# A change to a kernel

A Trainium2 kernel in raw Bass. Each change is traced through the code before it is run; then its result is given, and at the end why.

## The inputs

From the reference program:

~~~python
kernel_name = 'mk_audio_tower_d1_tok_audfeat512_r4_81dd2d'
~~~

The reference program's inputs, by name, type and shape:

~~~text
x: float32 [32, 125, 24]
L0_tok_W: float32 [128, 120]
L0_tok_b: float32 [128]
L0_tok_gamma: float32 [128]
L0_tok_beta: float32 [128]
L0_attn_Wq: float32 [128, 128]
L0_attn_bq: float32 [128]
L0_attn_Wk: float32 [128, 128]
L0_attn_bk: float32 [128]
L0_attn_Wv: float32 [128, 128]
L0_attn_bv: float32 [128]
L0_attn_Wo: float32 [128, 128]
L0_attn_bo: float32 [128]
L0_ffn_gate_w: float32 [16, 128]
L0_ffn_re_w1: float32 [16, 128, 512]
L0_ffn_re_b1: float32 [16, 512]
L0_ffn_re_w2: float32 [16, 512, 128]
L0_ffn_re_b2: float32 [16, 128]
L0_ffn_se_w1: float32 [2, 128, 512]
L0_ffn_se_b1: float32 [2, 512]
L0_ffn_se_w2: float32 [2, 512, 128]
L0_ffn_se_b2: float32 [2, 128]
~~~

## The kernel

This version passes the check below. Parts that the changes do not touch are left out, as marked.

~~~python
from contextlib import ExitStack
import concourse.bass as bass
from concourse import mybir
P = 128
F32 = mybir.dt.float32
ALU = mybir.AluOpType
ACT = mybir.ActivationFunctionType
# ... lines 8 to 15 stand in the diff
        out[name] = (at, at + width)
        at += width
    return out, at
def count(n, most):
    if isinstance(n, int):
        return None if n <= 0 else min(n, most)
    return n
def build(nc, xT, tok_w, columns, wide, rows, re_w1, re_w2, se_w1, se_w2, re_b2, se_b2, re_b1, out):
    D, B, T = xT.shape
    CTX = tok_w.shape[0] // D
    S = T - CTX + 1
    C = tok_w.shape[1]
    H, DH = 8, 16
    HP = 2 * DH
    G = H * HP // P
    E, _, F = re_w1.shape
    SH = se_w1.shape[0]
    EX = E + SH
    FB = F // P
    K = 4
    CB = 4
    NCH = B // CB
    CW = CB * S
    N = B * S
# ... lines 40 to 45 stand in the diff
    col_at, col_n = spans(COLUMNS)
    wide_at, wide_n = spans(WIDE)
    row_at, row_n = spans(ROWS)
    with ExitStack() as ctx:
        def sb(name, shape):
            return ctx.enter_context(nc.sbuf_tensor(name, shape, F32))
        def sem(name):
            return ctx.enter_context(nc.semaphore(name))
        cols_sb = sb("cols_sb", [P, col_n])
        wide_sb = sb("wide_sb", [P, wide_n])
        rows_sb = sb("rows_sb", [1, row_n])
        tokw_sb = sb("tokw_sb", [CTX * D, C])
        w_all = sb("w_all", [P, E, WE])
        w1_sb = sb("w1_sb", [P, SH, F])
        w2_sb = sb("w2_sb", [P, SH, FB, C])
        b2_sb = sb("b2_sb", [EX, C])
        xt_all = sb("xt_all", [P, B, S])
        store = sb("store", [P, B * C])
        hid_t = store[:, 0:B * S].rearrange("p (b s) -> p b s", b=B)
        x2_all = store[0:S, :].rearrange("p (b c) -> p b c", b=B)
        y_all = sb("y_all", [S, B, C])
# ... lines 67 to 82 left out
        w_t = sb("w_t", [P, 4, WE])
        w_flat = w_t[:, :, :].rearrange("p n w -> p (n w)")
        prob = w_flat[0:S, 0:16 * S].rearrange("s (p h n t) -> s p h n t", p=2, h=2, n=4)
        prob_t = w_flat[0:S, 16 * S:32 * S].rearrange("s (p h n t) -> s p h n t", p=2, h=2, n=4)
        hg_t = sb("hg_t", [P, 4, FB, TS])
        k_t = hg_t[:, :, :, :].rearrange("p n f t -> p (n f t)")[:, 0:4 * G * S].rearrange("p (n g s) -> p n g s", n=4, g=G)
        q_sb = sb("q_sb", [S, 2, H, DH])
        kden = sb("kden", [S, 2, H])
# ... lines 91 to 97 stand in the diff
        orec = sb("orec", [S, 2, H])
        onorm = sb("onorm", [S, 2, H, DH])
# ... lines 100 to 102 left out
        BE = B * E
        pick = w_flat[0:S, 0:K * BE].rearrange("s (k b e) -> s k b e", k=K, b=B)
        logits, left, hit = (w_flat[0:S, (K + n) * BE:(K + n + 1) * BE].rearrange("s (b e) -> s b e", b=B)
                             for n in range(3))
        h_flat = hg_t[:, :, :, :].rearrange("p n f t -> p (n f t)")
        chosen = h_flat[0:S, 0:BE].rearrange("s (b e) -> s b e", b=B)
        upto = h_flat[0:S, BE:3 * BE].rearrange("s (n b e) -> s n b e", n=2, b=B)
        top = sb("top", [S, K, B])
        first = sb("first", [S, B])
        zsum = sb("zsum", [S, B])
        zrec = sb("zrec", [S, B])
        gate_v = sb("gate_v", [S, K, B])
        comb = sb("comb", [S, B, EX])
# ... lines 116 to 122 stand in the diff
        tile_at = sb("tile_at", [S, E])
# ... lines 124 to 139 stand in the diff
        wqv = wide_sb[:, wide_at["wqv"][0]:wide_at["wqv"][1]]
        wo = wide_sb[:, wide_at["wo"][0]:wide_at["wo"][1]]
        gate_w = wide_sb[:, wide_at["gate"][0]:wide_at["gate"][1]]
        head_of = wide_sb[:, wide_at["head_of"][0]:wide_at["head_of"][1]].rearrange("p (g h) -> p g h", g=G)
        rank = wide_sb[0:S, wide_at["rank"][0]:wide_at["rank"][1]]
# ... lines 145 to 151 stand in the diff
        def column(name, n=0):
            at = col_at[name][0] + n
            return cols_sb[:, at:at + 1]
        ps = ctx.enter_context(nc.psum_tensor("ps", [P, 8, 512], F32))
# ... lines 156 to 159 left out
        w_in = sem("w_in")
# ... lines 161 to 218 left out
        x2t_kept = sem("x2t_kept")
        lg_psum = sem("lg_psum")
        lg_sb = sem("lg_sb")
# ... lines 222 to 224 left out
        cb_sb = sem("cb_sb")
        cbt_psum = sem("cbt_psum")
# ... lines 227 to 241 stand in the diff
        up_psum = sem("up_psum")
# ... lines 243 to 256 stand in the diff
                eng.wait_ge(s, n * per if per != 1 else n)
        def slots(eng, slot):
            lo = 4
            hi = B - 4
# ... lines 261 to 269 left out
        def pairs(eng, step, lag, lo):
            for i in range(lo):
                step(i, i % 2)
            with eng.Fori(lo, B - 1, 2) as i:
                for u in range(2):
# ... lines 275 to 290 stand in the diff
        @block.sync
        def _(sp):
            for i in range(CTX):
                sp.dma_start(xt_all[i * D:(i + 1) * D, :, :], xT[:, :, i:i + S]).then_inc(frames_in, 16)
            sp.dma_start(wide_sb[:, :], wide).then_inc(params_in, 16)
            sp.dma_start(rows_sb[:, :], rows).then_inc(params_in, 16)
            for e in range(0, E, 4):
                sp.dma_start(w_all[:, e:e + 4, 0:F], re_w1[e:e + 4].rearrange("e h f -> h e f")).then_inc(w_in, 16)
                for c in range(FB):
                    sp.dma_start(w_all[:, e:e + 4, F + FB + c * C:F + FB + (c + 1) * C],
                                 re_w2[e:e + 4, c * P:(c + 1) * P].rearrange("e p h -> p e h")).then_inc(w_in, 16)
            sp.dma_start(w_all[:, :, F:F + FB], re_b1).then_inc(w_in, 16)
            sp.dma_start(w1_sb[:, :, :], se_w1.rearrange("e h f -> h e f")).then_inc(w_in, 16)
            sp.dma_start(w2_sb[:, :, :, :].rearrange("p e c h -> p (e c) h"),
# ... lines 305 to 339 stand in the diff
        W_ALL = 16 * (E // 4 * (1 + FB) + 1 + 4)
        @block.gpsimd
        def _(pool):
            nc.gpsimd.memset(qpad[:, :, :, :], 0.0).then_inc(pads_zero, 1)
            nc.gpsimd.memset(v_pad[:, :, :, :], 0.0).then_inc(pads_zero, 1)
# ... lines 345 to 351 stand in the diff
            pairs(pool, keep_h2, 0, 0)
            def step(b, p):
                pool.wait_ge(x2_sb, b + 1)
                nc.gpsimd.tensor_copy(x2_all[:, b, :], x2[:, p, :]).then_inc(x2_kept, 1)
# ... lines 356 to 377 stand in the diff
            pe.wait_ge(tokw_in, 32)
            def tok_chunk(c, p):
# ... lines 380 to 388 left out
            def turn_y(b, p):
                pe.wait_ge(yt_sb, b + 1)
                after(pe, st_step, b - 1)
                nc.tensor.transpose(ps[0:S, 2 + p, 0:C], yt[:, p, :], ident).then_inc(y_psum, 1)
# ... lines 393 to 396 left out
            def slot(i, r):
# ... lines 398 to 478 left out
                if lives(i + 2):
# ... lines 480 to 482 left out
                    for g in range(G):
                        mm = nc.tensor.transpose(ps[:, M0, g * S:(g + 1) * S],
# ... lines 485 to 500 left out
            def gate_step(b, p):
# ... lines 502 to 505 left out
                if lives(b - 1):
                    pe.wait_ge(x2t_sb, b)
                    after(pe, lg_sb, b - 2)
# ... lines 509 to 519 stand in the diff
                    after(pe, cbt_sb, b - 1)
                    nc.tensor.transpose(ps[0:EX, 4 + p, 0:S], comb_b[:, p, :], ident_s).then_inc(cbt_psum, 1)
                if lives(b - 1):
                    pe.wait_ge(cbt_sb, b)
                    after(pe, b2_added, b - 2)
# ... lines 525 to 586 stand in the diff
            act.dma_start(cols_sb[:, :], columns).then_inc(tokw_in, 16)
            act.wait_ge(tokw_in, 32)
            with act.Fori(0, NCH - 1, 2) as c0:
                for u in range(2):
                    c = c0 + u
                    act.wait_ge(tok_psum, c + 1)
                    nc.scalar.activation(hid_t[:, bass.ts(c, CB), :].rearrange("p b s -> p (b s)"), ps[:, u, 0:CW],
                                         ACT.Relu, bias=column("tok_b")).then_inc(tok_sb, 1)
            act.wait_ge(bn_var, 1)
            nc.scalar.activation(bn_t[:, 1:2], bn_t[:, 0:1], ACT.Sqrt).then_inc(bn_std, 1)
            def keep_y(b, p):
                act.wait_ge(y_psum, b + 1)
                nc.scalar.copy(y_all[:, b, :], ps[0:S, 2 + p, 0:C]).then_inc(y_sb, 1)
# ... lines 600 to 605 left out
            def slot(i, r):
# ... lines 607 to 657 left out
            def keep_x2t(b, p):
                act.wait_ge(x2t_psum, b + 1)
                after(act, lg_psum, b - 1)
# ... lines 661 to 699 stand in the diff
            dve.wait_ge(tokw_in, 32)
            for c in range(NCH):
# ... lines 702 to 704 left out
            dve.wait_ge(tok_stats, NCH)
            v.bn_aggr(bn_mv[:, :], bn_st[:, :, :]).then_inc(bn_step, 1)
            dve.wait_ge(bn_step, 1)
            v.tensor_scalar(bn_t[:, 0:1], bn_mv[:, 1:2], BN_EPS, None, ALU.add).then_inc(bn_var, 1)
# ... lines 709 to 711 left out
            v.tensor_tensor(bn_t[:, 2:3], bn_t[:, 2:3], column("tok_gamma"), ALU.mult).then_inc(bn_step, 1)
            dve.wait_ge(bn_step, 3)
            v.scalar_tensor_tensor(bn_t[:, 3:4], bn_mv[:, 0:1], bn_t[:, 2:3], column("tok_beta"),
                                   ALU.mult, ALU.subtract).then_inc(bn_step, 1)
# ... lines 716 to 825 left out
            def gate_step(b, p):
                if lives(b):
                    after(dve, x2t_psum, b - 1)
                    after(dve, x2_kept, b - 1)
                    v.tensor_scalar(x2[:, p, :], y_all[:, b, :], mean2[:, bass.ds(b, 1)], rstd2[:, bass.ds(b, 1)],
                                    ALU.subtract, ALU.mult).then_inc(x2_sb, 1)
                if lives(b - 2):
                    dve.wait_ge(lg_psum, b - 1)
                    v.tensor_copy(logits[:, b - 2, :], ps[0:S, 2 + p, 0:E]).then_inc(lg_sb, 1)
            pairs(dve, gate_step, 2, 4)
            dve.wait_ge(lg_sb, B)
            steps = [0]
            def then(ins):
                steps[0] += 1
# ... lines 840 to 880 stand in the diff
                then(v.tensor_tensor(hit[:, :, :], left[:, :, :], top[:, k, :].unsqueeze(2).broadcast_to(wide3),
# ... lines 882 to 886 left out
                then(v.scalar_tensor_tensor(left[:, :, :], pick[:, k, :, :], -3.0e38, left[:, :, :],
                                            ALU.mult, ALU.add))
# ... lines 889 to 894 stand in the diff
                            ALU.subtract).then_inc(g_diff, 1)
# ... lines 896 to 901 left out
            v.tensor_tensor(gate_v[:, :, :], gate_v[:, :, :], first[:, :].unsqueeze(1).broadcast_to([S, K, B]),
                            ALU.subtract).then_inc(g_diff, 1)
# ... lines 904 to 908 left out
            for k in range(K):
                dst = comb[:, :, 0:E] if k == 0 else hit[:, :, :]
# ... lines 911 to 917 stand in the diff
                    v.tensor_copy(comb_b[:, p, :], comb[:, b, :]).then_inc(cb_sb, 1)
                if lives(b - 2):
                    d = b - 2
                    dve.wait_ge(b2_psum, d + 1)
# ... lines 922 to 969 stand in the diff
    from concourse import mybir as mb
    from concourse.bass_utils import run_bass_kernel_spmd
    a = {k: np.asarray(v) for k, v in inputs.items()}
    H, DH = 8, 16
    C = a["L0_tok_W"].shape[0]
    E, _, F = a["L0_ffn_re_w1"].shape
    B, T, D = a["x"].shape
    f32 = np.float32
    def padded_heads(w):
# ... lines 979 to 984 stand in the diff
    b1 = a["L0_ffn_se_b1"].reshape(-1, P).T
    re_b1 = a["L0_ffn_re_b1"].reshape(E, F // P, P).transpose(2, 0, 1)
    columns = np.concatenate([a["L0_tok_b"][:, None], a["L0_tok_gamma"][:, None], a["L0_tok_beta"][:, None],
                              padded_heads(a["L0_attn_bk"]).reshape(2, P).T, b1, a["L0_attn_bv"][:, None]], axis=1)
    wide = np.concatenate([padded_heads(a["L0_attn_Wk"].T), a["L0_attn_Wq"].T, a["L0_attn_Wv"].T, a["L0_attn_Wo"].T,
                           a["L0_ffn_gate_w"].T, np.eye(P, dtype=f32),
                           head_of.transpose(1, 0, 2).reshape(P, 2 * H),
# ... lines 992 to 1007 stand in the diff
~~~

## The check

Each version is built for the chip and then run in the instruction-level simulator with its race detector on. The run must end, and the outputs must be finite and agree with the reference within bounds. A version can fail by a data race, a semaphore race, a deadlock, NaN or inf, wrong values, a read of memory that it has not written, or a refusal by the build. The simulator fills memory that was never written with NaN and refuses most reads of bytes that still belong to an earlier tile. The race detector takes semaphore waits and drains, with what follows from them, as order. Queue order serves between TensorE's matmuls and transposes, except in the row-tile case below; on another engine it does not order a compute instruction's write after an earlier compute instruction's read, whatever the distance. It also counts as data races, when nothing orders them, two engines on one PSUM bank and 32-partition quadrant, reads included; two matmuls from different row tiles of one tiling mode into one bank and quadrant; and two Pool instructions in which different Q7 cores both read or both write the same 16 partitions, the cores being counted from each operand's start partition. A wait on an engine's compute instruction covers its earlier compute instructions. Most reads of SBUF or PSUM bytes last written under another tensor's name are refused, padding included.

## Change 1, to the kernel above

~~~diff
--- before.py
+++ after.py
@@ -8,8 +8,9 @@
 AX = mybir.AxisListType
 COLUMNS = [("tok_b", 1), ("tok_gamma", 1), ("tok_beta", 1), ("bk", 2), ("b1", 8), ("bv", 1)]
 WIDE = [("wk", 256), ("wqv", 256), ("wo", 128), ("gate", 16), ("ident", 128), ("head_of", 16), ("rank", 16),
-        ("before", 128), ("every", 128), ("before_e", 256), ("bq", 128)]
-ROWS = [("bo", 128), ("ones", 128), ("tile_no", 136)]
+        ("before", 128), ("every", 128), ("before_e", 256), ("bq", 128), ("numbers", 136), ("item_no", 128),
+        ("spare_no", 136)]
+ROWS = [("bo", 128), ("ones", 128)]
 def spans(groups):
     at, out = 0, {}
     for name, width in groups:
@@ -40,6 +41,8 @@
     TS = P
     NT = (K * N + E * (TS - 1)) // TS
     WE = F + FB + FB * C
+    U = 8
+    PRE = 4
     MAGIC = 12582912.0
     BN_EPS = LN_EPS = 1e-5
     ATT_EPS = 1e-6
@@ -91,7 +94,8 @@
         krec = sb("krec", [S, 2, H])
         qpad = sb("qpad", [S, 2, H, HP])
         q_t = sb("q_t", [P, 2, G, S])
-        v_pad = sb("v_pad", [S, 4, H, HP])
+        pad_v = sb("pad_v", [P, 4 * H * HP])
+        v_pad = pad_v[0:S, :].rearrange("s (n h d) -> s n h d", n=4, h=H)
         o_pad = sb("o_pad", [P, 2, G, S])
         bo_v = sb("bo_v", [1, C])
         smax = sb("smax", [S, 2, 2, 4])
@@ -116,7 +120,6 @@
         comb_b = sb("comb_b", [S, 2, EX])
         comb_t = sb("comb_t", [EX, 2, S])
         act_t = sb("act_t", [P, 2, FB, CW])
-        zeros = sb("zeros", [P, 4 * C])
         total = sb("total", [S, E])
         tiles_of = sb("tiles_of", [S, E])
         tile_pairs = sb("tile_pairs", [S, E, E])
@@ -124,16 +127,23 @@
         tile_end = sb("tile_end", [S, E])
         slot_at = sb("slot_at", [S, E])
         slot_f = sb("slot_f", [S, K, B])
-        slot_u = ctx.enter_context(nc.sbuf_tensor("slot_u", [S, K, B], mybir.dt.uint32))
+        slot_tile = sb("slot_tile", [S, K, B])
+        slot_row = sb("slot_row", [S, K, B])
         tile_e = sb("tile_e", [1, NT])
         tile_u = ctx.enter_context(nc.sbuf_tensor("tile_u", [1, NT], mybir.dt.int32))
-        xg = sb("xg", [P, 4, C])
+        item_of = sb("item_of", [P, NT])
+        token_of = sb("token_of", [P, NT])
+        item_u = ctx.enter_context(nc.sbuf_tensor("item_u", [P, NT], mybir.dt.uint32))
+        token_u = ctx.enter_context(nc.sbuf_tensor("token_u", [P, NT], mybir.dt.uint32))
+        row_hot = h_flat[0:S, 0:4 * TS].rearrange("s (n r) -> s n r", n=4)
+        tile_hot = h_flat[0:S, 4 * TS:4 * TS + 4 * NT].rearrange("s (n t) -> s n t", n=4)
+        xg = sb("xg", [P, U, C])
         xg_t = sb("xg_t", [P, 4, TS])
-        yg = sb("yg", [P, 4, C])
-        back = act_t[0:S, :, :, :].rearrange("s u f w -> s (u f w)")[:, 0:4 * K * C]\
-            .rearrange("s (n k c) -> s n k c", n=4, k=K)
-        slots_x = nc.dram_tensor("slots_x", [NT * TS, C], F32, kind="Internal").ap()
-        slots_y = nc.dram_tensor("slots_y", [NT * TS, C], F32, kind="Internal").ap()
+        yg = pad_v[:, 0:U * C].rearrange("p (n c) -> p n c", n=U)
+        shared = x2_all
+        back = w_flat[0:S, 0:8 * K * C].rearrange("s (n b k c) -> s n b k c", n=4, b=2, k=K)
+        tokens = nc.dram_tensor("tokens", [N, C], F32, kind="Internal").ap()
+        results = nc.dram_tensor("results", [1 + K * N + NT * TS, C], F32, kind="Internal").ap()
         ident = wide_sb[:, wide_at["ident"][0]:wide_at["ident"][1]]
         ident_s = ident[0:S, 0:S]
         wk = wide_sb[:, wide_at["wk"][0]:wide_at["wk"][1]].rearrange("p (g c) -> p g c", g=G)
@@ -145,7 +155,9 @@
         before = wide_sb[0:S, wide_at["before"][0]:wide_at["before"][0] + S]
         every = wide_sb[0:S, wide_at["every"][0]:wide_at["every"][0] + S]
         before_e = wide_sb[0:S, wide_at["before_e"][0]:wide_at["before_e"][1]].rearrange("p (e f) -> p e f", e=E)
-        tile_no = rows_sb[0:1, row_at["tile_no"][0]:row_at["tile_no"][1]]
+        numbers = wide_sb[:, wide_at["numbers"][0]:wide_at["numbers"][1]]
+        item_no = wide_sb[0:S, wide_at["item_no"][0]:wide_at["item_no"][1]]
+        spare_no = wide_sb[:, wide_at["spare_no"][0]:wide_at["spare_no"][1]]
         bq = wide_sb[0:S, wide_at["bq"][0]:wide_at["bq"][1]]
         bo = rows_sb[0:1, row_at["bo"][0]:row_at["bo"][1]]
         ones = rows_sb[0:1, row_at["ones"][0]:row_at["ones"][0] + S]
@@ -227,15 +239,15 @@
         cbt_sb = sem("cbt_sb")
         b2_psum = sem("b2_psum")
         b2_added = sem("b2_added")
-        zero_sb = sem("zero_sb")
-        zero_out = sem("zero_out")
         x2_kept = sem("x2_kept")
         chosen_ok = sem("chosen_ok")
         ranks_psum = sem("ranks_psum")
-        slots_ok = sem("slots_ok")
+        tokens_out = sem("tokens_out")
+        hot_sb = sem("hot_sb")
+        items_psum = sem("items_psum")
+        items_ok = sem("items_ok")
         tiles_ok = sem("tiles_ok")
-        scattered = sem("scattered")
-        xg_in = [sem(f"xg_in{n}") for n in range(4)]
+        xg_in = [sem(f"xg_in{n}") for n in range(U)]
         w_t_sb = sem("w_t_sb")
         xg_psum = sem("xg_psum")
         xg_sb = sem("xg_sb")
@@ -243,14 +255,15 @@
         up_sb = sem("up_sb")
         down_psum = sem("down_psum")
         yg_sb = sem("yg_sb")
-        yg_out = [sem(f"yg_out{n}") for n in range(4)]
+        yg_out = [sem(f"yg_out{n}") for n in range(U)]
         back_in = [sem(f"back_in{n}") for n in range(4)]
         part = sem("part")
+        routed_added = sem("routed_added")
         y_done = sem("y_done")
         f1_psum = sem("f1_psum")
         f1_sb = sem("f1_sb")
         f2_psum = sem("f2_psum")
-        f2_added = sem("f2_added")
+        shared_sb = sem("shared_sb")
         def after(eng, s, n, most=B, per=1):
             n = count(n, most)
             if n is not None:
@@ -275,16 +288,26 @@
                     step(i + u, u)
             for i in range(B, B + lag):
                 step(i, i % 2)
+        def items(eng, step):
+            for n in range(4):
+                step(n, n)
+            with eng.Fori(4, K * B - 4 - 3, 4) as n:
+                for u in range(4):
+                    step(n + u, u)
+            for n in range(K * B - 4, K * B):
+                step(n, n % 4)
         def slots_of_tiles(eng, slot):
-            lo = 4
-            hi = lo + (NT - 2 - lo) // 4 * 4
+            lo = U
+            hi = lo + (NT - 2 - lo) // U * U
             for i in range(-2, lo):
-                slot(i, i % 4)
-            with eng.Fori(lo, hi - 3, 4) as i:
-                for u in range(4):
+                slot(i, i % U)
+            with eng.Fori(lo, hi - (U - 1), U) as i:
+                for u in range(U):
                     slot(i + u, u)
             for i in range(hi, NT):
-                slot(i, i % 4)
+                slot(i, i % U)
+        def rounds(t, r, first):
+            return 16 * (t // U + first) if isinstance(t, int) else t * (16 // U) + (16 * first - 16 // U * r)
         def has(t):
             return not isinstance(t, int) or 0 <= t < NT
         block = ctx.enter_context(nc.Block())
@@ -305,35 +328,23 @@
                          se_w2.rearrange("e (c p) h -> p (e c) h", p=P)).then_inc(w_in, 16)
             sp.dma_start(b2_sb[0:E, :], re_b2).then_inc(w_in, 16)
             sp.dma_start(b2_sb[E:EX, :], se_b2).then_inc(w_in, 16)
-            sp.wait_ge(zero_sb, 1)
-            per = NT * TS * C // P
-            sp.dma_start(slots_x.rearrange("(p n) c -> p (n c)", p=P).rearrange("p (r w) -> p r w", w=4 * C),
-                         zeros[:, :].unsqueeze(1).broadcast_to([P, per // (4 * C), 4 * C])).then_inc(zero_out, 16)
-            sp.wait_ge(scattered, 16 * K * B)
-            def load(t, r):
-                after(sp, xg_psum, t - 3, NT)
-                sp.dma_start(xg[:, r, :], slots_x[bass.ts(t, TS), :]).then_inc(xg_in[r], 16)
-            def save(t, r):
-                sp.wait_ge(yg_sb, t + 1)
-                sp.dma_start(slots_y[bass.ts(t, TS), :], yg[:, r, :]).then_inc(yg_out[r], 16)
-            def slot(i, r):
-                if has(i + 4) or i < 0:
-                    if isinstance(i, int) and i == -2:
-                        for t in range(2):
-                            load(t, t)
-                    load(i + 4, r)
-                if has(i):
-                    save(i, r)
-            lo, hi = 4, 4 + (NT - 4 - 4) // 4 * 4
-            for i in range(-2, lo):
-                slot(i, i % 4)
-            with sp.Fori(lo, hi - 3, 4) as i:
+            with sp.Fori(0, NCH) as c:
+                sp.wait_ge(x2_kept, c * CB + CB)
+                sp.dma_start(tokens.rearrange("(b s) c -> s b c", s=S)[:, bass.ts(c, CB), :],
+                             x2_all[:, bass.ts(c, CB), :]).then_inc(tokens_out, 16)
+            for r in range(U):
+                sp.wait_ge(yg_out[r], 16 * ((NT - r + U - 1) // U))
+            items_y = results[1:1 + K * N, :].rearrange("(b s k) c -> s b k c", s=S, k=K)
+            def fetch(m, r):
+                after(sp, routed_added, 2 * m - 6)
+                sp.dma_start(back[:, r, :, :, :], items_y[:, bass.ds(2 * m, 2), :, :]).then_inc(back_in[r], 16)
+            for m in range(4):
+                fetch(m, m)
+            with sp.Fori(4, B // 2 - 3, 4) as m:
                 for u in range(4):
-                    slot(i + u, u)
-            for i in range(hi, NT):
-                slot(i, i % 4)
+                    fetch(m + u, u)
             with sp.Fori(0, NCH) as c:
-                sp.wait_ge(y_done, c * CB + CB)
+                sp.wait_ge(y_done, c + 1)
                 sp.dma_start(out.rearrange("b t c -> t b c")[:, bass.ts(c, CB), :],
                              y_all[:, bass.ts(c, CB), :]).then_inc(stored, 16)
             sp.wait_ge(stored, 16 * NCH)
@@ -345,7 +356,6 @@
             pool.wait_ge(pads_zero, 2)
             nc.gpsimd.memset(v_pad[:, :, :, DH:DH + 1], 1.0).then_inc(pads_zero, 1)
             nc.gpsimd.memset(comb[:, :, :], 1.0 / SH).then_inc(pads_zero, 1)
-            nc.gpsimd.memset(zeros[:, :], 0.0).then_inc(zero_sb, 1)
             def keep_h2(b, p):
                 pool.wait_ge(h2_sb, b + 1)
                 nc.gpsimd.tensor_copy(y_all[:, b, :], h2[:, p, :]).then_inc(h2_kept, 1)
@@ -356,22 +366,24 @@
                 pool.wait_ge(x2t_sb, b + 1)
                 nc.gpsimd.tensor_copy(xt_all[:, b, :], x2t[:, p, :]).then_inc(x2t_kept, 1)
             pairs(pool, step, 0, 0)
-            pool.wait_ge(x2_kept, B)
-            pool.wait_ge(zero_out, 16)
-            pool.wait_ge(slots_ok, 1)
-            for b in range(B):
-                for k in range(K):
-                    pool.indirect_dma_start(slots_x, bass.IndirectOffsetOnAxis(ap=slot_u[:, k, b:b + 1], axis=0),
-                                            x2_all[:, b, :], None).then_inc(scattered, 16)
-            for r in range(4):
-                pool.wait_ge(yg_out[r], 16 * ((NT - r + 3) // 4))
-            for b in range(B):
-                if b >= 4:
-                    pool.wait_ge(y_done, b - 3)
-                for k in range(K):
-                    pool.indirect_dma_start(back[:, b % 4, k, :], None, slots_y,
-                                            bass.IndirectOffsetOnAxis(ap=slot_u[:, k, b:b + 1], axis=0))\
-                        .then_inc(back_in[b % 4], 16)
+            pool.wait_ge(tokens_out, 16 * NCH)
+            pool.wait_ge(items_ok, 2)
+            def load(t):
+                if t >= U:
+                    pool.wait_ge(xg_psum, t - U + 1)
+                pool.indirect_dma_start(xg[:, t % U, :], None, tokens,
+                                        bass.IndirectOffsetOnAxis(ap=token_u[:, t:t + 1], axis=0))\
+                    .then_inc(xg_in[t % U], 16)
+            def save(t):
+                pool.wait_ge(yg_sb, t + 1)
+                pool.indirect_dma_start(results, bass.IndirectOffsetOnAxis(ap=item_u[:, t:t + 1], axis=0),
+                                        yg[:, t % U, :], None).then_inc(yg_out[t % U], 16)
+            for t in range(U):
+                load(t)
+            for t in range(NT):
+                save(t)
+                if t + U < NT:
+                    load(t + U)
         @block.tensor
         def _(pe):
             pe.wait_ge(frames_in, 16 * CTX)
@@ -509,11 +521,63 @@
                     nc.tensor.matmul(ps[0:S, 3 - p, 0:E], x2t[:, 1 - p, :], gate_w,
                                      start=True, stop=True).then_inc(lg_psum, 1)
             pairs(pe, gate_step, 1, 4)
+            pe.wait_ge(w_in, W_ALL)
+            pe.wait_ge(x2t_kept, B)
+            def chunk(c):
+                for e in range(SH):
+                    for fb in range(FB):
+                        after(pe, f1_sb, c * (SH * FB) + (e * FB + fb - FB + 1), 10 ** 6)
+                        nc.tensor.matmul(ps[:, fb, 0:CW], w1_sb[:, e, fb * P:(fb + 1) * P],
+                                         xt_all[:, bass.ts(c, CB), :], start=True, stop=True).then_inc(f1_psum, 1)
+                after(pe, shared_sb, c, 10 ** 6)
+                for s in range(CB):
+                    for e in range(SH):
+                        if s == 0:
+                            pe.wait_ge(f1_sb, c * (SH * FB) + (e + 1) * FB)
+                        for fb in range(FB):
+                            mm = nc.tensor.matmul(ps[0:S, 4, s * C:(s + 1) * C], act_t[:, e, fb, s * S:(s + 1) * S],
+                                                  w2_sb[:, e, fb, :], start=(e == 0 and fb == 0),
+                                                  stop=(e == SH - 1 and fb == FB - 1))
+                mm.then_inc(f2_psum, 1)
+            chunk(0)
+            chunk(1)
             pe.wait_ge(chosen_ok, 1)
             flat = chosen[:, :, :].rearrange("s b e -> s (b e)")
             nc.tensor.matmul(ps[0:S, 6, 0:B * E], before, flat, start=True, stop=True).then_inc(ranks_psum, 1)
             nc.tensor.matmul(ps[0:S, 7, 0:B * E], every, flat, start=True, stop=True).then_inc(ranks_psum, 1)
-            pe.wait_ge(w_in, W_ALL)
+            chunk(2)
+            def item_step(n, p):
+                pe.wait_ge(hot_sb, 2 * n + 2)
+                start = isinstance(n, int) and n == 0
+                stop = isinstance(n, int) and n == K * B - 1
+                nc.tensor.matmul(ps[:, 5, 0:NT], row_hot[:, p, :], tile_hot[:, p, :],
+                                 start=start, stop=stop).then_inc(items_psum, 1)
+            items(pe, item_step)
+            chunk(3)
+            def slot(i, r):
+                if has(i + 2):
+                    t, q = i + 2, (r + 2) % U
+                    pe.wait_ge(xg_in[q], rounds(t, q, 1))
+                    after(pe, xg_sb, t - 1, NT)
+                    nc.tensor.transpose(ps[:, q % 2, 0:TS], xg[:, q, :], ident).then_inc(xg_psum, 1)
+                if has(i + 1):
+                    t, q = i + 1, (r + 1) % U
+                    pe.wait_ge(xg_sb, t + 1)
+                    pe.wait_ge(w_t_sb, t + 1)
+                    after(pe, up_sb, (t - 1), NT)
+                    for fb in range(FB):
+                        mm = nc.tensor.matmul(ps[:, 2 + q % 2, fb * TS:(fb + 1) * TS], w_t[:, q % 4, fb * P:(fb + 1) * P],
+                                              xg_t[:, q % 4, :], start=True, stop=True)
+                    mm.then_inc(up_psum, 1)
+                if has(i):
+                    pe.wait_ge(up_sb, i + 1)
+                    after(pe, yg_sb, i - 1, NT)
+                    for fb in range(FB):
+                        at = F + FB + fb * C
+                        mm = nc.tensor.matmul(ps[:, 4 + r % 2, 0:C], hg_t[:, r % 4, fb, :], w_t[:, r % 4, at:at + C],
+                                              start=(fb == 0), stop=(fb == FB - 1))
+                    mm.then_inc(down_psum, 1)
+            slots_of_tiles(pe, slot)
             def bias_step(b, p):
                 if lives(b):
                     pe.wait_ge(cb_sb, b + 1)
@@ -525,62 +589,8 @@
                     nc.tensor.matmul(ps[0:S, 7 - p, 0:C], comb_t[:, 1 - p, :], b2_sb[:, :],
                                      start=True, stop=True).then_inc(b2_psum, 1)
             pairs(pe, bias_step, 1, 4)
-            pe.wait_ge(x2t_kept, B)
-            pe.wait_ge(b2_added, B)
-            def up(c, e, n):
-                for fb in range(FB):
-                    if fb == 0:
-                        pass
-                    v = count(n * FB + fb + 1 - FB, 10 ** 6)
-                    if v is not None:
-                        pe.wait_ge(f1_sb, v)
-                    nc.tensor.matmul(ps[:, fb, 0:CW], w1_sb[:, e, fb * P:(fb + 1) * P],
-                                     xt_all[:, bass.ts(c, CB), :], start=True, stop=True).then_inc(f1_psum, 1)
-            def down(n, e):
-                pe.wait_ge(f1_sb, n * FB + FB)
-                v = count((n - 1) * CB, 10 ** 6)
-                if v is not None:
-                    pe.wait_ge(f2_added, v)
-                for s in range(CB):
-                    for fb in range(FB):
-                        mm = nc.tensor.matmul(ps[0:S, 4 + e % 2, s * C:(s + 1) * C],
-                                              act_t[:, e % 2, fb, s * S:(s + 1) * S], w2_sb[:, e, fb, :],
-                                              start=(fb == 0), stop=(fb == FB - 1))
-                    mm.then_inc(f2_psum, 1)
-            def chunk(c):
-                up(c, 0, c * SH)
-                for e in range(SH):
-                    if e + 1 < SH:
-                        up(c, e + 1, c * SH + e + 1)
-                    down(c * SH + e, e)
-            chunk(0)
-            with pe.Fori(1, NCH) as c:
+            for c in range(PRE, NCH):
                 chunk(c)
-            pe.wait_ge(f2_added, NCH * SH * CB)
-            def slot(i, r):
-                if has(i + 2):
-                    t, q = i + 2, (r + 2) % 4
-                    pe.wait_ge(xg_in[q], 16 * (t // 4 + 1) if isinstance(t, int) else t * 4 + (16 - 4 * q))
-                    after(pe, xg_sb, t - 1, NT)
-                    nc.tensor.transpose(ps[:, q % 2, 0:TS], xg[:, q, :], ident).then_inc(xg_psum, 1)
-                if has(i + 1):
-                    t, q = i + 1, (r + 1) % 4
-                    pe.wait_ge(xg_sb, t + 1)
-                    pe.wait_ge(w_t_sb, t + 1)
-                    after(pe, up_sb, (t - 1), NT)
-                    for fb in range(FB):
-                        mm = nc.tensor.matmul(ps[:, 2 + q % 2, fb * TS:(fb + 1) * TS], w_t[:, q, fb * P:(fb + 1) * P],
-                                              xg_t[:, q, :], start=True, stop=True)
-                    mm.then_inc(up_psum, 1)
-                if has(i):
-                    pe.wait_ge(up_sb, i + 1)
-                    after(pe, yg_sb, i - 1, NT)
-                    for fb in range(FB):
-                        at = F + FB + fb * C
-                        mm = nc.tensor.matmul(ps[:, 4 + r % 2, 0:C], hg_t[:, r, fb, :], w_t[:, r, at:at + C],
-                                              start=(fb == 0), stop=(fb == FB - 1))
-                    mm.then_inc(down_psum, 1)
-            slots_of_tiles(pe, slot)
         @block.scalar
         def _(act):
             act.dma_start(tokw_sb[:, :], tok_w).then_inc(tokw_in, 16)
@@ -661,39 +671,41 @@
                 after(act, x2t_kept, b - 1)
                 nc.scalar.copy(x2t[:, p, :], ps[:, p, 0:S]).then_inc(x2t_sb, 1)
             pairs(act, keep_x2t, 0, 2)
+            def chunk(c):
+                for e in range(SH):
+                    after(act, f2_psum, c, 10 ** 6)
+                    for fb in range(FB):
+                        act.wait_ge(f1_psum, c * (SH * FB) + (e * FB + fb + 1))
+                        nc.scalar.activation(act_t[:, e, fb, :], ps[:, fb, 0:CW], ACT.Gelu,
+                                             bias=column("b1", e * FB + fb)).then_inc(f1_sb, 1)
+                act.wait_ge(f2_psum, c + 1)
+                nc.scalar.activation(shared[:, c * CB:(c + 1) * CB, :].rearrange("s b c -> s (b c)"),
+                                     ps[0:S, 4, 0:CB * C], ACT.Copy, scale=1.0 / SH).then_inc(shared_sb, 1)
+            act.wait_ge(tokens_out, 16 * NCH)
+            for c in range(PRE):
+                chunk(c)
             act.wait_ge(g_diff, 2)
             nc.scalar.activation(left[:, :, :], left[:, :, :], ACT.Exp).then_inc(g_exp, 1)
             nc.scalar.activation(gate_v[:, :, :], gate_v[:, :, :], ACT.Exp).then_inc(g_exp, 1)
             act.wait_ge(g_diff, 3)
             nc.scalar.activation(gate_v[:, :, :], gate_v[:, :, :], ACT.Exp).then_inc(g_exp, 1)
+            def slot(i, r):
+                if has(i + 1):
+                    t, q = i + 1, (r + 1) % U
+                    act.wait_ge(up_psum, t + 1)
+                    after(act, down_psum, t - 3, NT)
+                    for fb in range(FB):
+                        g = nc.scalar.activation(hg_t[:, q % 4, fb, :], ps[:, 2 + q % 2, fb * TS:(fb + 1) * TS], ACT.Gelu,
+                                                 bias=w_t[:, q % 4, F + fb:F + fb + 1])
+                    g.then_inc(up_sb, 1)
+            slots_of_tiles(act, slot)
             def keep_comb_t(b, p):
                 act.wait_ge(cbt_psum, b + 1)
                 after(act, b2_psum, b - 1)
                 nc.scalar.copy(comb_t[:, p, :], ps[0:EX, 4 + p, 0:S]).then_inc(cbt_sb, 1)
             pairs(act, keep_comb_t, 0, 2)
-            def chunk(c):
-                for e in range(SH):
-                    n = c * SH + e
-                    v = count((n - 1) * CB, 10 ** 6)
-                    if v is not None:
-                        act.wait_ge(f2_psum, v)
-                    for fb in range(FB):
-                        act.wait_ge(f1_psum, n * FB + fb + 1)
-                        nc.scalar.activation(act_t[:, e % 2, fb, :], ps[:, fb, 0:CW], ACT.Gelu,
-                                             bias=column("b1", e * FB + fb)).then_inc(f1_sb, 1)
-            chunk(0)
-            with act.Fori(1, NCH) as c:
+            for c in range(PRE, NCH):
                 chunk(c)
-            def slot(i, r):
-                if has(i + 1):
-                    t, q = i + 1, (r + 1) % 4
-                    act.wait_ge(up_psum, t + 1)
-                    after(act, down_psum, t - 3, NT)
-                    for fb in range(FB):
-                        g = nc.scalar.activation(hg_t[:, q, fb, :], ps[:, 2 + q % 2, fb * TS:(fb + 1) * TS], ACT.Gelu,
-                                                 bias=w_t[:, q, F + fb:F + fb + 1])
-                    g.then_inc(up_sb, 1)
-            slots_of_tiles(act, slot)
         @block.vector
         def _(dve):
             v = nc.vector
@@ -840,41 +852,6 @@
                 ins.then_inc(gstep, 1)
                 dve.wait_ge(gstep, steps[0])
             wide3 = [S, B, E]
-            def slots_of_tokens():
-                dve.wait_ge(ranks_psum, 2)
-                cnt = ps[0:S, 7, 0:B * E].rearrange("s (b e) -> s b e", e=E)
-                rank_in = ps[0:S, 6, 0:B * E].rearrange("s (b e) -> s b e", e=E)
-                then(v.tensor_copy(upto[:, 0, :, :], cnt))
-                a, d = 0, 1
-                while d < B:
-                    then(v.tensor_tensor(upto[:, 1 - a, d:B, :], upto[:, a, d:B, :], upto[:, a, 0:B - d, :], ALU.add))
-                    then(v.tensor_copy(upto[:, 1 - a, 0:d, :], upto[:, a, 0:d, :]))
-                    a, d = 1 - a, 2 * d
-                then(v.tensor_scalar(total[:, :], upto[:, a, B - 1, :], 1.0 / TS, (TS - 1) / (2.0 * TS),
-                                     ALU.mult, ALU.add))
-                then(v.tensor_scalar(total[:, :], total[:, :], MAGIC, None, ALU.add))
-                then(v.tensor_scalar(tiles_of[:, :], total[:, :], MAGIC, None, ALU.subtract))
-                then(v.tensor_tensor(tile_pairs[:, :, :], before_e, tiles_of[:, :].unsqueeze(1).broadcast_to([S, E, E]),
-                                     ALU.mult))
-                then(v.tensor_reduce(tile_at[:, :], tile_pairs[:, :, :], AX.X, ALU.add))
-                then(v.tensor_tensor(tile_end[:, :], tile_at[:, :], tiles_of[:, :], ALU.add))
-                then(v.tensor_scalar(slot_at[:, :], tile_at[:, :], float(TS), None, ALU.mult))
-                o = 1 - a
-                then(v.tensor_tensor(upto[:, o, :, :], upto[:, a, :, :], cnt, ALU.subtract))
-                then(v.tensor_tensor(upto[:, o, :, :], upto[:, o, :, :], rank_in, ALU.add))
-                then(v.tensor_tensor(upto[:, o, :, :], upto[:, o, :, :],
-                                     slot_at[:, :].unsqueeze(1).broadcast_to([S, B, E]), ALU.add))
-                for k in range(K):
-                    then(v.tensor_tensor(hit[:, :, :], pick[:, k, :, :], upto[:, o, :, :], ALU.mult))
-                    then(v.tensor_reduce(slot_f[:, k, :], hit[:, :, :], AX.X, ALU.add))
-                v.tensor_copy(slot_u[:, :, :], slot_f[:, :, :]).then_inc(slots_ok, 1)
-                ended = act_t[0:1, :, :, :].rearrange("o u f w -> o (u f w)")[:, 0:NT * E]\
-                    .rearrange("o (t e) -> o t e", e=E)
-                then(v.tensor_tensor(ended, tile_end[0:1, :].unsqueeze(1).broadcast_to([1, NT, E]),
-                                     tile_no.unsqueeze(2).broadcast_to([1, NT, E]), ALU.is_le))
-                then(v.tensor_reduce(tile_e[:, :], ended, AX.X, ALU.add))
-                v.tensor_scalar(tile_u[:, :], tile_e[:, :], float(E - 1), None, ALU.min).then_inc(tiles_ok, 1)
-                dve.wait_ge(tiles_ok, 1)
             then(v.tensor_copy(left[:, :, :], logits[:, :, :]))
             for k in range(K):
                 then(v.tensor_reduce(top[:, k, :], left[:, :, :], AX.X, ALU.max))
@@ -889,6 +866,62 @@
             then(v.tensor_tensor(chosen[:, :, :], pick[:, 0, :, :], pick[:, 1, :, :], ALU.add))
             then(v.tensor_tensor(chosen[:, :, :], chosen[:, :, :], pick[:, 2, :, :], ALU.add))
             v.tensor_tensor(chosen[:, :, :], chosen[:, :, :], pick[:, 3, :, :], ALU.add).then_inc(chosen_ok, 1)
+            dve.wait_ge(ranks_psum, 2)
+            cnt = ps[0:S, 7, 0:B * E].rearrange("s (b e) -> s b e", e=E)
+            rank_in = ps[0:S, 6, 0:B * E].rearrange("s (b e) -> s b e", e=E)
+            then(v.tensor_copy(upto[:, 0, :, :], cnt))
+            a, d = 0, 1
+            while d < B:
+                then(v.tensor_tensor(upto[:, 1 - a, d:B, :], upto[:, a, d:B, :], upto[:, a, 0:B - d, :], ALU.add))
+                then(v.tensor_copy(upto[:, 1 - a, 0:d, :], upto[:, a, 0:d, :]))
+                a, d = 1 - a, 2 * d
+            then(v.tensor_scalar(total[:, :], upto[:, a, B - 1, :], 1.0 / TS, (TS - 1) / (2.0 * TS),
+                                 ALU.mult, ALU.add))
+            then(v.tensor_scalar(total[:, :], total[:, :], MAGIC, None, ALU.add))
+            then(v.tensor_scalar(tiles_of[:, :], total[:, :], MAGIC, None, ALU.subtract))
+            then(v.tensor_tensor(tile_pairs[:, :, :], before_e, tiles_of[:, :].unsqueeze(1).broadcast_to([S, E, E]),
+                                 ALU.mult))
+            then(v.tensor_reduce(tile_at[:, :], tile_pairs[:, :, :], AX.X, ALU.add))
+            then(v.tensor_tensor(tile_end[:, :], tile_at[:, :], tiles_of[:, :], ALU.add))
+            then(v.tensor_scalar(slot_at[:, :], tile_at[:, :], float(TS), None, ALU.mult))
+            o = 1 - a
+            then(v.tensor_tensor(upto[:, o, :, :], upto[:, a, :, :], cnt, ALU.subtract))
+            then(v.tensor_tensor(upto[:, o, :, :], upto[:, o, :, :], rank_in, ALU.add))
+            then(v.tensor_tensor(upto[:, o, :, :], upto[:, o, :, :],
+                                 slot_at[:, :].unsqueeze(1).broadcast_to([S, B, E]), ALU.add))
+            for k in range(K):
+                then(v.tensor_tensor(hit[:, :, :], pick[:, k, :, :], upto[:, o, :, :], ALU.mult))
+                then(v.tensor_reduce(slot_f[:, k, :], hit[:, :, :], AX.X, ALU.add))
+            then(v.tensor_scalar(slot_tile[:, :, :], slot_f[:, :, :], 1.0 / TS, -(TS - 1) / (2.0 * TS),
+                                 ALU.mult, ALU.add))
+            then(v.tensor_scalar(slot_tile[:, :, :], slot_tile[:, :, :], MAGIC, None, ALU.add))
+            then(v.tensor_scalar(slot_tile[:, :, :], slot_tile[:, :, :], MAGIC, None, ALU.subtract))
+            then(v.scalar_tensor_tensor(slot_row[:, :, :], slot_tile[:, :, :], -float(TS), slot_f[:, :, :],
+                                        ALU.mult, ALU.add))
+            row_at_n = slot_row[:, :, :].rearrange("s k b -> s (k b)")
+            tile_at_n = slot_tile[:, :, :].rearrange("s k b -> s (k b)")
+            def item_step(n, p):
+                after(dve, items_psum, n - 3, K * B)
+                v.tensor_scalar(row_hot[:, p, :], numbers[0:S, 0:TS], row_at_n[:, bass.ds(n, 1)], None,
+                                ALU.is_equal).then_inc(hot_sb, 1)
+                v.tensor_scalar(tile_hot[:, p, :], numbers[0:S, 0:NT], tile_at_n[:, bass.ds(n, 1)],
+                                item_no[:, bass.ds(n, 1)], ALU.is_equal, ALU.mult).then_inc(hot_sb, 1)
+            items(dve, item_step)
+            dve.wait_ge(items_psum, K * B)
+            found = ps[:, 5, 0:NT]
+            then(v.scalar_tensor_tensor(item_of[:, :], found, 0.0, spare_no, ALU.is_equal, ALU.mult))
+            then(v.tensor_scalar(token_of[:, :], found, 1.0 / K, -(K + 1) / (2.0 * K), ALU.mult, ALU.add))
+            then(v.tensor_tensor(item_of[:, :], item_of[:, :], found, ALU.add))
+            then(v.tensor_scalar(token_of[:, :], token_of[:, :], MAGIC, None, ALU.add))
+            then(v.tensor_scalar(token_of[:, :], token_of[:, :], MAGIC, 0.0, ALU.subtract, ALU.max))
+            v.tensor_copy(token_u[:, :], token_of[:, :]).then_inc(items_ok, 1)
+            v.tensor_copy(item_u[:, :], item_of[:, :]).then_inc(items_ok, 1)
+            ended = h_flat[0:1, 0:NT * (E - 1)].rearrange("o (t e) -> o t e", t=NT)
+            then(v.tensor_tensor(ended, tile_end[0:1, 0:E - 1].unsqueeze(1).broadcast_to([1, NT, E - 1]),
+                                 numbers[0:1, 0:NT].unsqueeze(2).broadcast_to([1, NT, E - 1]), ALU.is_le))
+            then(v.tensor_reduce(tile_e[:, :], ended, AX.X, ALU.add))
+            v.tensor_copy(tile_u[:, :], tile_e[:, :]).then_inc(tiles_ok, 1)
+            dve.wait_ge(tiles_ok, 1)
             v.tensor_tensor(left[:, :, :], logits[:, :, :], top[:, 0, :].unsqueeze(2).broadcast_to(wide3),
                             ALU.subtract).then_inc(g_diff, 1)
             v.tensor_tensor(gate_v[:, :, :], top[:, :, :], top[:, 0, :].unsqueeze(1).broadcast_to([S, K, B]),
@@ -911,7 +944,21 @@
                 then(v.tensor_tensor(dst, pick[:, k, :, :], gate_v[:, k, :].unsqueeze(2).broadcast_to(wide3), ALU.mult))
                 if k:
                     then(v.tensor_tensor(comb[:, :, 0:E], comb[:, :, 0:E], hit[:, :, :], ALU.add))
-            slots_of_tokens()
+            def slot(i, r):
+                if has(i + 2):
+                    t, q = i + 2, (r + 2) % U
+                    e = dve.value_load(tile_u[0:1, bass.ds(t, 1)], min_val=0, max_val=E - 1)
+                    after(dve, down_psum, t - 3, NT)
+                    v.tensor_copy(w_t[:, q % 4, :], w_all[:, e, :]).then_inc(w_t_sb, 1)
+                    dve.wait_ge(xg_psum, t + 1)
+                    after(dve, up_psum, t - 3, NT)
+                    v.tensor_copy(xg_t[:, q % 4, :], ps[:, q % 2, 0:TS]).then_inc(xg_sb, 1)
+                if has(i):
+                    dve.wait_ge(down_psum, i + 1)
+                    if not (isinstance(i, int) and i < U):
+                        dve.wait_ge(yg_out[r], rounds(i, r, 0))
+                    v.tensor_copy(yg[:, r, :], ps[:, 4 + r % 2, 0:C]).then_inc(yg_sb, 1)
+            slots_of_tiles(dve, slot)
             def bias_step(b, p):
                 if lives(b):
                     after(dve, cbt_psum, b - 1)
@@ -922,48 +969,25 @@
                     v.tensor_tensor(y_all[:, d, :], ps[0:S, 6 + p, 0:C], y_all[:, d, :], ALU.add).then_inc(b2_added, 1)
             pairs(dve, bias_step, 2, 4)
             dve.wait_ge(b2_added, B)
-            def chunk(c):
-                for e in range(SH):
-                    n = c * SH + e
-                    dve.wait_ge(f2_psum, n * CB + CB)
-                    if e:
-                        dve.wait_ge(f2_added, n * CB)
-                    for s in range(CB):
-                        b = c * CB + s
-                        v.scalar_tensor_tensor(y_all[:, b, :], ps[0:S, 4 + e % 2, s * C:(s + 1) * C],
-                                               1.0 / SH, y_all[:, b, :],
-                                               ALU.mult, ALU.add).then_inc(f2_added, 1)
-            chunk(0)
-            with dve.Fori(1, NCH) as c:
-                chunk(c)
-            def slot(i, r):
-                if has(i + 2):
-                    t, q = i + 2, (r + 2) % 4
-                    e = dve.value_load(tile_u[0:1, bass.ds(t, 1)], min_val=0, max_val=E - 1)
-                    after(dve, down_psum, t - 3, NT)
-                    v.tensor_copy(w_t[:, q, :], w_all[:, e, :]).then_inc(w_t_sb, 1)
-                    dve.wait_ge(xg_psum, t + 1)
-                    after(dve, up_psum, t - 3, NT)
-                    v.tensor_copy(xg_t[:, q, :], ps[:, q % 2, 0:TS]).then_inc(xg_sb, 1)
-                if has(i):
-                    dve.wait_ge(down_psum, i + 1)
-                    if not (isinstance(i, int) and i < 4):
-                        dve.wait_ge(yg_out[r], 16 * (i // 4) if isinstance(i, int) else i * 4 - 4 * r)
-                    v.tensor_copy(yg[:, r, :], ps[:, 4 + r % 2, 0:C]).then_inc(yg_sb, 1)
-            slots_of_tiles(dve, slot)
-            def combine(b, r):
-                dve.wait_ge(back_in[r], 16 * b + (64 - 16 * r))
+            def combine(b, r, half):
                 for k in range(K):
-                    ins = v.scalar_tensor_tensor(y_all[:, b, :], back[:, r, k, :], gate_v[:, k, bass.ds(b, 1)],
+                    ins = v.scalar_tensor_tensor(y_all[:, b, :], back[:, r, half, k, :], gate_v[:, k, bass.ds(b, 1)],
                                                  y_all[:, b, :], ALU.mult, ALU.add)
                     if k < K - 1:
                         ins.then_inc(part, 1)
                         dve.wait_ge(part, b * (K - 1) + (k + 1))
                     else:
-                        ins.then_inc(y_done, 1)
-            with dve.Fori(0, B - 3, 4) as b:
-                for u in range(4):
-                    combine(b + u, u)
+                        ins.then_inc(routed_added, 1)
+            with dve.Fori(0, B - 7, 8) as b:
+                for u in range(8):
+                    if u % 2 == 0:
+                        dve.wait_ge(back_in[u // 2], b * 2 + 16)
+                    combine(b + u, u // 2, u % 2)
+            dve.wait_ge(routed_added, B)
+            for c in range(NCH):
+                dve.wait_ge(shared_sb, c + 1)
+                seqs = slice(c * CB, (c + 1) * CB)
+                v.tensor_tensor(y_all[:, seqs, :], y_all[:, seqs, :], shared[:, seqs, :], ALU.add).then_inc(y_done, 1)
 def kernel(**inputs):
     import numpy as np
     import concourse.bacc as bacc
@@ -979,6 +1003,11 @@
         o = np.zeros(w.shape[:-1] + (H, 2 * DH), f32)
         o[..., :DH] = w.reshape(w.shape[:-1] + (H, DH))
         return o.reshape(w.shape[:-1] + (2 * H * DH,))
+    S, K = T - a["L0_tok_W"].shape[1] // D + 1, 4
+    NT = (K * B * S + E * (P - 1)) // P
+    item_no = np.zeros((P, K, B), f32)
+    item_no[0:S] = 1 + (np.arange(B)[None, None, :] * S + np.arange(S)[:, None, None]) * K + np.arange(K)[None, :, None]
+    item_no = item_no.reshape(P, K * B)
     head_of = np.zeros((2, P, H), f32)
     for h in range(H):
         head_of[h // 4, 32 * (h % 4):32 * (h % 4) + DH, h] = 1.0
@@ -992,16 +1021,17 @@
                            np.broadcast_to(np.arange(E, 0, -1, dtype=f32), (P, E)),
                            np.triu(np.ones((P, P), f32), 1), np.ones((P, P), f32),
                            np.broadcast_to(np.tril(np.ones((E, E), f32), -1).reshape(1, -1), (P, E * E)),
-                           np.broadcast_to(a["L0_attn_bq"], (P, C))], axis=1)
-    rows = np.concatenate([a["L0_attn_bo"], np.ones(P, f32),
-                           np.arange(136, dtype=f32)])[None, :]
+                           np.broadcast_to(a["L0_attn_bq"], (P, C)),
+                           np.broadcast_to(np.arange(NT, dtype=f32), (P, NT)), item_no,
+                           1 + K * B * S + P * np.arange(NT, dtype=f32)[None, :] + np.arange(P, dtype=f32)[:, None]],
+                          axis=1)
+    rows = np.concatenate([a["L0_attn_bo"], np.ones(P, f32)])[None, :]
     arrays = {"xT": a["x"].transpose(2, 0, 1), "tok_w": a["L0_tok_W"].T, "columns": columns, "wide": wide,
               "rows": rows, "re_w1": a["L0_ffn_re_w1"], "re_w2": a["L0_ffn_re_w2"], "se_w1": a["L0_ffn_se_w1"],
               "se_w2": a["L0_ffn_se_w2"], "re_b2": a["L0_ffn_re_b2"], "se_b2": a["L0_ffn_se_b2"], "re_b1": re_b1}
     arrays = {k: np.ascontiguousarray(v) for k, v in arrays.items()}
     nc = bacc.Bacc("TRN2", target_bir_lowering=False, num_devices=1)
     args = [nc.dram_tensor(k, v.shape, mb.dt.from_np(v.dtype), kind="ExternalInput").ap() for k, v in arrays.items()]
-    S = T - a["L0_tok_W"].shape[1] // D + 1
     args.append(nc.dram_tensor("y", (B, S, C), mb.dt.float32, kind="ExternalOutput").ap())
     build(nc, *args)
     return run_bass_kernel_spmd(nc, [arrays], core_ids=[0]).results[0]["y"]
~~~

### Trace

1. The hunks in order.
 - WIDE gains numbers, item_no and spare_no. ROWS loses tile_no.
 - U=8 and PRE=4 are added.
 - v_pad becomes a view of pad_v. zeros goes.
 - New slot_tile, slot_row, item_of, token_of, item_u and token_u. row_hot and tile_hot lie in hg_t, yg in pad_v, shared in x2_all, back in w_t. DRAM tensors become tokens and results.
 - Semaphores: tokens_out, hot_sb, items_psum, items_ok, routed_added and shared_sb are new; xg_in and yg_out grow to 8.
 - items, the U-slot slots_of_tiles and rounds are added.
 - sync stores tokens and fetches back. Pool gathers xg and scatters yg.
 - TensorE: chunk(0) and chunk(1) come straight after gate_step, then ranks (banks 6, 7), chunk(2), items (bank 5), chunk(3), slots, bias, later chunks.
 - ScalarE: chunks 0 to 3 precede the Exps and add shared. VectorE: slot computation, one-hots, slots, then bias, combine, add shared.
 - The host builds the new arrays.

2. Sizes. item_no is 128 = K*B, so B=32. NT=136 with E=16 gives S=121 from (128*S + 2032)//128. prob_t needs 32*121=3872 of 4*WE, which takes FB=4 and WE=1028. b1 has 8 columns, so SH=2. CW=484 fits a 512-column bank. act_t[:, e] with e in 0..1 is in range.

3. Do the views fit? back ends at 8*4*128=4096 of 4112. tile_hot ends at 512+544=1056 of 2048, and ended at 136*15=2040 of 2048. yg takes 1024 of pad_v's 1024. All fit. SBUF grows by 1600-544 for parameters, 2176 for the item tables, 512 for slot_tile and slot_row less slot_u, and 2048 (xg) less 4096 (zeros, old yg): 1696 bytes per partition. The total cannot be formed from the printed lines.

4. Semaphore counts for eight slots. `rounds(t, q, 1)` at t=10, q=2 gives 20+16-4=32, the second load of slot 2. For VectorE, rounds(8, 0, 0)=16, the first save of slot 0. The last waits on sync are 16*((136-r+7)//8)=272, or 17 saves each, and 17*8=136. back_in at b=8 waits 32; fetch(4) waits routed_added 2, when b=0 and b=1 have left slot 0. The counts agree.

5. Reused memory. Can row_hot overwrite chosen while TensorE reads it? VectorE first passes `dve.wait_ge(ranks_psum, 2)`, so no. One-hot slot reuse waits items_psum n-3, which covers matmul n-4. ended follows items_psum 128. shared overwrites x2_all only after ScalarE's `act.wait_ge(tokens_out, 16 * NCH)`. back is fetched after all yg_out, which follows the last w_t read through up_sb, down_psum and yg_sb. These close.

6. Now the moved TensorE chunks and their banks. `ps[:, fb, 0:CW]` with fb 0..3 writes banks 0, 1, 2, 3 over all partitions. The preceding gate_step puts x2 transposes in banks 0 and 1 (ScalarE reads `ps[:, p, 0:S]`) and logits in `ps[0:S, 3 - p, 0:E]`, banks 2 and 3. Who has finished reading when chunk(0) begins?

7. Banks 0 and 1: `pe.wait_ge(x2t_kept, B)` reaches 32 only after Pool waited x2t_sb 32, which follows ScalarE's last copy. That part is ordered.

8. Banks 2 and 3: TensorE's final gate step is b=32, p=0, with lives(31). It passes `after(pe, lg_sb, b - 2)`, that is lg_sb 30, and writes logits 31 into bank 3. Logits 30 went into bank 2 at b=31, p=1. VectorE reads logits 30 at its b=32 from `ps[0:S, 2 + p, 0:E]`, bank 2, making lg_sb 31, and logits 31 at b=33 from bank 3, making lg_sb 32. On leaving pairs, TensorE knows only lg_sb 30.

9. Waits before the overwrite: `pe.wait_ge(w_in, W_ALL)`, DMA only, and x2t_kept 32. Could x2t_kept imply the copies indirectly? Pool's chain reaches VectorE through x2_sb 32, produced at VectorE's b=31 before that step's copy of logits 29. The copies of 30 and 31 come later in VectorE's program. ScalarE's `after(act, lg_psum, b - 1)` concerns TensorE's work, not VectorE's copies. The chain supplies no such order.

10. Inside chunk(0), e=0: `after(pe, f1_sb, c * (SH * FB) + (e * FB + fb - FB + 1), 10 ** 6)` gives -3, -2, -1, 0 for fb 0..3, and count returns None for each. So fb=2 writes bank 2 and fb=3 writes bank 3 with no wait. The bank 3 case is plainest: the matmul for logits 31 is followed on TensorE by those matmuls, while the reader must first see lg_psum 32. TensorE queue order says nothing about VectorE having read.

11. The old code ran bias_step first, whose cb_sb waits follow VectorE's `dve.wait_ge(lg_sb, B)`, and the old chunk also had `pe.wait_ge(b2_added, B)`. Both guards left the path to chunk(0). The next TensorE wait tied to later VectorE work is chosen_ok, after chunk(0) and chunk(1). The Trainium skill's PSUM page says that a TensorE write and a VectorE read on one bank and quadrant at once raise a collision with no hardware stall, and it asks for a semaphore guard by bank and quadrant. Here even the columns overlap: 0:16 within 0:484.

12. Remaining places. Bank 4: slot's down write waits up_sb, after ScalarE's reading of chunk 3. Bank 5: slot waits w_t_sb, later in VectorE order than the reads of found. Banks 0 to 3 at slot: chunk(3) waited f1_sb 32. Bias follows cb_sb, after the last yg copy. Chunk 4 waits shared_sb 4. No cycle shows: ScalarE's chunks 0 to 3 need TensorE, which needs VectorE's chosen and one-hots, all before g_diff.

13. Forecast: the unordered pair is TensorE's chunk(0) matmuls with fb=2 and 3 against VectorE's last two logits copies. No printed wait orders them, so a detector that goes by semaphore order should report it on every schedule; overwritten logits would be a consequence. The data race is expected first, with an unseen space total as the lesser doubt.

Verdict before the run: it fails with a data race (chance of passing: 4 in 100).

### Result

The version failed with a data race.

~~~text
PsumBankConflict: PSUM bank conflict (core 0): PE WRITE(ps) and the earlier DVE READ(ps) both use PSUM bank 2, partitions 0-31, and nothing orders them: the earlier instruction is DVE instruction #732 and engine PE is only synchronized with DVE instructions through #731.
Prior Instruction I-4991 : DVE TensorCopy wait:S[lg_psum]>=31 out=[dt.float32@w_t_set+2528:[[4112, 121], [1, 16]]] in=[dt.float32@ps_set+1024:[[4096, 121], [1, 16]]]  update:S[lg_sb]++1
Current Instruction I-2362 :  PE Matmult out=[dt.float32@ps_set+1024:[[4096, 128], [1, 484]]] in=[dt.float32@xt_all_set:[[3872, 128], [1, 484]], dt.float32@w1_sb_set+256:[[1024, 128], [1, 128]]] start_tensor_calc=True stop_tensor_calc=True tile_size=(128, 128) tile_position=(0, 0)  update:S[f1_psum]++1
~~~

## Trying a fix

Steps 8 to 10 found this fault. DVE instruction #732 waits for lg_psum 31 and copies logits 30 from bank 2; the PE matmul with fb=2 overwrites that bank, ordered only through #731. Waiting for lg_sb 32 before chunk(0) also protects bank 3.

~~~diff
--- before.py
+++ after.py
@@ -524,4 +524,5 @@
             pe.wait_ge(w_in, W_ALL)
             pe.wait_ge(x2t_kept, B)
+            pe.wait_ge(lg_sb, B)
             def chunk(c):
                 for e in range(SH):
~~~

lg_sb reaches 32 only after VectorE has copied logits 31, so both final copies precede the bank 2 and bank 3 matmuls. Those copies need only gate-step work already issued on TensorE, so the wait adds no cycle and no storage. The first fault stopped the run early; the long item, gather and combine paths have not yet been exercised, which is the main remaining risk. Chance of passing: 77 in 100.

The patched version passed the check.

The pass confirms that the wait closes the race, and the item, gather and combine paths named in the forecast also ran clean; the patched version was not run on a chip. The patch cures the fault. It also holds the fb=0 and fb=1 matmuls, whose banks need no such wait, so they can no longer overlap the last two copies. A wait before the first chunk's fb=2 matmul would keep that overlap.

## Why change 1 failed

The rule is in the check and on the Trainium skill's PSUM page: two engines on one bank and quadrant need a semaphore between them, and TensorE's queue order does not order VectorE's reads. Before the change, `chosen_ok`, the cb_sb waits and `pe.wait_ge(b2_added, B)` stood ahead of the chunk, all later than VectorE's `dve.wait_ge(lg_sb, B)`. A chip is exposed too: the page reports an error and wrong data on overlap.

The trace in hindsight. The forecast before the first run was right. Step 8 decided it by finding how far TensorE's knowledge of lg_sb reaches, and steps 9 and 10 excluded every other order. Recounted: S=121, the 1696-byte growth, 272 for yg_out, 32 for back_in at b=8, and f1_sb 32 after chunk 3 all hold.

The message names bank 2; step 10 called bank 3 the plainest, and step 13 named both. Step 3 left the total space open; the failing version reached the simulator and the patched version passed, so space was no obstacle. The pass agrees with the closings in steps 4, 5 and 12. They include the bias steps, where the first cb_sb increment follows the last yg copy in VectorE's order.

To carry over. When a matmul block is moved earlier on TensorE, list the last accesses by other engines to each PSUM bank and quadrant it writes. Check that a wait ahead of each such write covers them, the final lagged reads included, because a loop's own reuse wait can stop short of those and the block's first trips may have no wait.
